# A change to a kernel

A Trainium2 kernel in raw Bass. Each change is traced through the code before it is run; then its result is given, and at the end why.

## The inputs

From the reference program:

~~~python
kernel_name = 'mk_metaformer_d2_conv_nhwc256_r4_c0e1d2'
~~~

The reference program's inputs, by name, type and shape:

~~~text
x: float32 [32, 16, 16, 64]
L0_conv_w1: float32 [3, 3, 64, 64]
L0_conv_b1: float32 [64]
L0_conv_w2: float32 [3, 3, 64, 64]
L0_conv_b2: float32 [64]
L0_ffn_router_w: float32 [8, 64]
L0_ffn_w1: float32 [8, 64, 64]
L0_ffn_b1: float32 [8, 64]
L0_ffn_w2: float32 [8, 64, 64]
L0_ffn_b2: float32 [8, 64]
L1_conv_Wd: float32 [8, 64, 64]
L1_conv_Wc: float32 [64, 512]
L1_conv_bc: float32 [64]
L1_ffn_Wr: float32 [64, 8]
L1_ffn_br: float32 [8]
L1_ffn_W1: float32 [8, 64, 64]
L1_ffn_b1: float32 [8, 64]
L1_ffn_g1: float32 [8, 64]
L1_ffn_be1: float32 [8, 64]
L1_ffn_m1: float32 [8, 64]
L1_ffn_v1: float32 [8, 64]
L1_ffn_W2: float32 [8, 64, 64]
L1_ffn_b2: float32 [8, 64]
L1_ffn_g2: float32 [8, 64]
L1_ffn_be2: float32 [8, 64]
L1_ffn_m2: float32 [8, 64]
L1_ffn_v2: float32 [8, 64]
L1_ffn_Wo: float32 [8, 64, 64]
L1_ffn_bo: float32 [8, 64]
~~~

## The kernel

This version passes the check below. Parts that the changes do not touch are left out, as marked.

~~~python
from contextlib import ExitStack
import concourse.bass as bass
from concourse import mybir
ALU = mybir.AluOpType
ACT = mybir.ActivationFunctionType
AX = mybir.AxisListType
F32 = mybir.dt.float32
F32R = mybir.dt.float32r
P = 128
B, H, W, C = 32, 16, 16, 64
E = 8
T = 4
NP = B // 2
KP = E // 2
CH = P * T
NB = NP // 2
T2 = 2 * T
NG = 4
GP = NP // NG
M = H * W
PADH, PADW = H + 2, W + 2
EPS_C, EPS_T, EPS_BN = 1e-6, 1e-5, 1e-3
ROUNDS = 3
DIRECTIONS = [(0, -1), (1, -1), (1, 0), (1, 1), (0, 1), (-1, 1), (-1, 0), (-1, -1)]
VECS = ["L1_ffn_b1", "L1_ffn_g1", "L1_ffn_be1", "L1_ffn_m1", "L1_ffn_v1",
# ... lines 26 to 32 left out
NROWS = ROW_B1 + E
def wait(eng, sem, value):
    if isinstance(value, int) and value <= 0:
        return
    eng.wait_ge(sem, value)
def rep(ap, axis, n):
    shape = list(ap.shape)
    shape[axis] = n
    return ap.broadcast_to(shape)
def metaformer_kernel(nc, a, out):
    ctx = ExitStack()
    with ctx:
        def sb(name, shape, dt=F32):
            return ctx.enter_context(nc.sbuf_tensor(name, shape, dt))
# ... lines 47 to 51 left out
        bank = [pair[i // 2][:, i % 2, :] for i in range(8)]
        x = sb("x", [P, NP, T * C])
        xn = sb("xn", [P, NP, T * C])
# ... lines 55 to 60 left out
        ident = sb("ident", [P, P])
        same_img = sb("same_img", [P, P])
        half_ident = sb("half_ident", [P, C])
        half_mean = sb("half_mean", [P, P])
# ... lines 65 to 67 left out
        neg_half = sb("neg_half", [P, 16])
        pos_half = sb("pos_half", [P, 16])
        vec_rows = sb("vec_rows", [NROWS, P])
# ... lines 71 to 78 left out
        wd = sb("wd", [P, 4, C])
        wc = sb("wc", [C, 8, C])
        wdT = sb("wdT", [C, 8, 2, C])
        wcT = sb("wcT", [C, 8, C])
        vconv = sb("vconv", [P, 8, C])
# ... lines 84 to 89 left out
        br = sb("br", [P, E])
        bn1 = sb("bn1", [P, 2, KP])
# ... lines 92 to 101 stand in the diff
            sb(name, [P, 2, 16]) for name in ("quarter_var", "half_std", "inv_std", "var_over", "twice_std", "tok_rstd",
                                              "tok_bias", "share_1", "share"))
        xT = sb("xT", [P, 2, 2, CH])
        trace = sb("trace", [P, NP])
        rtrace = sb("rtrace", [P, NP])
        trm = sb("trm", [P, NP])
# ... lines 108 to 113 stand in the diff
        g1 = sb("g1", [P, NP])
        g2 = sb("g2", [P, NP])
        gspread = sb("gspread", [P, NP, C])
        xc = sb("xc", [P, T2, C])
# ... lines 118 to 149 left out
        S = sem
        x_in = [S(f"x_in{g}") for g in range(NG)]
        x_first = [S(f"x_first{half}") for half in range(2)]
        w_gate, w_moe, w_conv, w_ffn, w_vec = S("w_gate"), S("w_moe"), S("w_conv"), S("w_ffn"), S("w_vec")
# ... lines 154 to 165 stand in the diff
        tok_var_over = S("tok_var_over")
        tok_twice_std = S("tok_twice_std")
        tok_rstd_ready = S("tok_rstd_ready")
        tok_bias_ready = S("tok_bias_ready")
        tok_share_1 = S("tok_share_1")
        tok_share = S("tok_share")
        tok_normed_scalar = S("tok_normed_scalar")
        tok_centred_pool = S("tok_centred_pool")
        tok_normed_pool = S("tok_normed_pool")
        rows_T = S("rows_T")
        rows_T_copied = S("rows_T_copied")
        trace_done = S("trace_done")
        trace_ready = S("trace_ready")
        rtrace_ready = S("rtrace_ready")
        trace_scaled = S("trace_scaled")
        root_trace = S("root_trace")
# ... lines 182 to 196 left out
        conv2_tanh = S("conv2_tanh")
        gate_rows_ready = S("gate_rows_ready")
        gate_in_psum = S("gate_in_psum")
        gate_ready = S("gate_ready")
        first_x1 = S("first_x1")
# ... lines 202 to 208 stand in the diff
        moe_normed = S("moe_normed")
        moe_residual = S("moe_residual")
# ... lines 211 to 261 left out
        x_dram = a["x"].rearrange("b h w c -> (b h w c)").rearrange("(i p n) -> p i n", p=P, n=T * C)
        o_dram = out.rearrange("b h w c -> (b h w c)").rearrange("(i p n) -> p i n", p=P, n=T * C)
# ... lines 264 to 270 stand in the diff
        def group(g):
            return slice(GP * g, GP * (g + 1))
        def state(g, n):
            return bank[g][:, 0:GP * (C + 1)].rearrange("p (i c) -> p i c", c=C + 1)[:, :, 0:n]
        block = ctx.enter_context(nc.Block())
        @block.sync
        def _(sp):
# ... lines 278 to 284 stand in the diff
                sp.dma_start(vec_rows[ROW[name]:ROW[name] + KP, :],
                             a[name].rearrange("(k two) h -> k (two h)", two=2)).then_inc(w_vec, 16)
            for half in range(2):
                s = slice(C * half, C * (half + 1))
                sp.dma_start(vec_rows[ROW_GB1:ROW_GB1 + 1, s], a["L0_conv_b1"].rearrange("(a c) -> a c", a=1)).then_inc(w_vec, 16)
                sp.dma_start(vec_rows[ROW_GB2:ROW_GB2 + 1, s], a["L0_conv_b2"].rearrange("(a c) -> a c", a=1)).then_inc(w_vec, 16)
# ... lines 291 to 300 stand in the diff
                sp.dma_start(gw2[s, :], a["L0_conv_w2"][1, 1]).then_inc(w_gate, 16)
            for half in range(2):
                s = slice(C * half, C * (half + 1))
                sp.dma_start(w1f[s, :].rearrange("p (e h) -> p e h", e=E), a["L0_ffn_w1"].rearrange("e c h -> c e h")).then_inc(w_moe, 16)
                sp.dma_start(w2[s, :, :], a["L0_ffn_w2"].rearrange("e h c -> h e c")).then_inc(w_moe, 16)
            for th in range(2):
                for it in range(T):
                    first = T * E * th + it
# ... lines 309 to 334 left out
        W_GATE, W_VEC, W_MOE, W_CONV, W_FFN = 64, 16 * (len(VECS) + 10), 16 * 12, 48, 16 * 12
# ... lines 336 to 344 left out
        def _(pool):
# ... lines 346 to 357 left out
            pool.wait_ge(consts, 15)
            g.memset(same_img[0:C, 0:C], 1.0).then_inc(consts, 1)
            pool.wait_ge(consts, 16)
            g.memset(same_img[C:P, C:P], 1.0).then_inc(consts, 1)
            pool.wait_ge(consts, 17)
            def fill(tile, value, base, pattern):
# ... lines 364 to 405 stand in the diff
                g.tensor_scalar(bn_t[:, 2 * i, :], col("L1_ffn_v" + n), EPS_BN, None, ALU.add).then_inc(bn_step, 1)
            for i in range(2):
                pool.wait_ge(bn_step, i + 1)
                g.tensor_tensor(bn_t[:, 2 * i + 1, :], bn_t[:, 2 * i, :], neg_half[:, 0:KP], ALU.pow).then_inc(bn_pow, 1)
# ... lines 410 to 420 left out
            def moe_x1(b):
# ... lines 422 to 425 left out
                gb = rep(gate[:, 2 * b:2 * b + 2, :].rearrange("p i (o c) -> p i o c", o=1), 2, T)
                g.tensor_tensor(gx, gx, gb, ALU.mult).then_inc(gated, 1)
                pool.wait_ge(gated, b)
                g.tensor_tensor(blk(x, b), blk(x, b), blk(xn, b), ALU.add).then_inc(x1_ready, 1)
# ... lines 430 to 438 stand in the diff
            def moe_sub(b):
# ... lines 440 to 446 stand in the diff
                    return
                pool.wait_ge(moe_centred, b + 1)
# ... lines 449 to 451 left out
                g.tensor_tensor(xnb[:, b % 2].rearrange("p (t i) c -> p t i c", i=2), xc[:, :, :].rearrange("p (i t) c -> p t i c", i=2),
                                rep(rstd[:, 0:T2].rearrange("p (i t o) -> p t i o", i=2, o=1), 3, C), ALU.mult).then_inc(moe_normed, 1)
            def moe_resid(b):
                if b >= NB:
                    return
                pool.wait_ge(moe_normed, b + 1)
                xb = blk(x, b).rearrange("p (i t) c -> p t i c", i=2)
# ... lines 459 to 467 stand in the diff
            moe_mult(2)
            moe_resid(1)
            moe_x1(4)
# ... lines 471 to 510 left out
        def _(dve):
            v = nc.vector
            def over(col, n, c=C):
                return rep(col.rearrange("p (n o) -> p n o", o=1), 2, c)
# ... lines 515 to 564 stand in the diff
                v.tensor_reduce(trace[:, gs], bank[gr][:, COL_TRACE:COL_TRACE + 16].rearrange("p (i t) -> p i t", t=T), AX.X,
                                ALU.add).then_inc(trace_ready, 1)
                dve.wait_ge(trace_ready, gr + 1)
                v.reciprocal(rtrace[:, gs], trace[:, gs]).then_inc(rtrace_ready, 1)
                v.tensor_scalar(trm[:, gs], trace[:, gs], (1.5 ** (ROUNDS + 2) / C) ** 2 / M, None, ALU.mult).then_inc(trace_scaled, 1)
            def normal(gr):
                dve.wait_ge(rtrace_ready, gr + 1)
                dve.wait_ge(gram_done, gr + 1)
                v.tensor_tensor(Pm[:, group(gr), 0:C], state(gr, C), over(rtrace[:, group(gr)], GP), ALU.mult).then_inc(A_ready, 1)
            def take_q(gr, k):
# ... lines 575 to 580 left out
            def take_p(gr, k):
                n = C if k % 2 else C + 1
                dve.wait_ge(ns_cube[gr], k + 1)
                v.scalar_tensor_tensor(out=Pm[:, group(gr), 0:n], in0=state(gr, n), scalar=-THIRD[k], in1=Qm[:, group(gr), 0:n],
                                       op0=ALU.mult, op1=ALU.add).then_inc(ns_p[gr], 1)
            def apply_third(gr):
                gs = group(gr)
                dve.wait_ge(third_vec, gr + 1)
                v.scalar_tensor_tensor(out=cvec[:, gs], in0=bank[gr][:, COL_THIRD:COL_THIRD + GP], scalar=-THIRD[ROUNDS], in1=Qm[:, gs, C],
                                       op0=ALU.mult, op1=ALU.add).then_inc(third_applied, 1)
            def apply_fourth(gr):
# ... lines 592 to 596 left out
                dve.wait_ge(root_trace, gr + 1)
                v.tensor_tensor(yv[:, gs], yh[:, gs], root[:, gs], ALU.mult).then_inc(y_ready, 1)
            def gate_rows(gr):
                gs = group(gr)
                dve.wait_ge(conv2_tanh, gr + 1)
# ... lines 602 to 629 stand in the diff
                dve.wait_ge(moe_centred, b + 1)
                wait(dve, moe_residual, b - 1)
                wait(dve, tok_T, b - 1)
                v.tensor_tensor(xnb[:, u].rearrange("p (t i) c -> p t i c", i=2), xc[:, :, :].rearrange("p (i t) c -> p t i c", i=2),
                                rep(rstd[:, 0:T2].rearrange("p (i t o) -> p t i o", i=2, o=1), 3, C), ALU.mult).then_inc(moe_normed, 1)
            ROUTE = 16
            def route(b, part, ahead=NB):
                base = ROUTE * b
# ... lines 638 to 642 left out
                def step(n, after):
                    dve.wait_ge(route_step, base + after)
                if part == 0:
# ... lines 646 to 652 left out
                    TT(raw1, raw1, rank[:, :], ALU.mult).then_inc(route_step, 1)
                    moe_stat(ahead, 2)
                    step(4, 3)
                    v.tensor_reduce(mx(2), by_e(raw1), AX.X, ALU.max).then_inc(route_step, 1)
# ... lines 657 to 666 stand in the diff
                    wait(dve, route_tanh, b)
                    TT(mx(4), mx(1), mx(0), ALU.subtract).then_inc(route_step, 1)
                    TT(by_e(one2), by_e(tmp), bc(mx(1)), ALU.is_equal).then_inc(route_step, 1)
# ... lines 670 to 679 stand in the diff
                    TT(diff, one2, one1[:, :], ALU.subtract).then_inc(route_step, 1)
                    TT(both[:, :], one1[:, :], one2, ALU.add).then_inc(route_step, 1)
                if part == 2:
# ... lines 683 to 728 left out
            def scale_f2():
                dve.wait_ge(s2_spread, 1)
                dve.wait_ge(w_ffn, W_FFN)
                for j in range(2):
                    s2 = bank[6][halves(j), :].rearrange("p (k n) -> p k n", n=P)[:, :, halves(j)]
                    v.tensor_tensor(f2[halves(j), :, :], f2[halves(j), :, :], s2, ALU.mult).then_inc(f2_scaled, 1)
            def x1_gated(b):
                dve.wait_ge(gate_ready, 1)
                gx = blk(xn, 0).rearrange("p (i t) c -> p i t c", t=T)
                gb = rep(gate[:, 0:2, :].rearrange("p i (o c) -> p i o c", o=1), 2, T)
                v.tensor_tensor(gx, gx, gb, ALU.mult).then_inc(first_x1, 1)
            def x1_added(b):
# ... lines 741 to 819 stand in the diff
                flat = b2sel[halves(half), :, :, :].rearrange("p k s e -> p (k s e)")
                step = 2 * E + 2
                for part in range(2):
                    first = E * part + half
                    v.tensor_copy(flat[:, first:first + (KP - 1) * step + 1:step], bn2[halves(half), 1, :]).then_inc(b2_sel, 1)
# ... lines 825 to 833 stand in the diff
            for b in range(NB - 1):
                if b == 0:
                    route(1, 2)
# ... lines 837 to 845 left out
                if b + 2 < NB:
                    route(b + 2, 0, b + 4)
# ... lines 848 to 855 stand in the diff
            moe_scale(b, 1)
# ... lines 857 to 937 left out
        def _(act_e):
            s = nc.scalar
            def half_std_of(gr):
                act_e.wait_ge(tok_quarter_var, gr + 1)
                wait(act_e, tok_twice_std, gr - 1)
                s.activation(half_std[:, gr % 2, :], quarter_var[:, gr % 2, :], ACT.Sqrt).then_inc(tok_half_std, 1)
            def tok_norm(gr):
                act_e.wait_ge(tok_bias_ready, gr + 1)
                xg = x[:, group(gr), :].rearrange("p i (t c) -> p (i t) c", c=C)
# ... lines 947 to 951 left out
            def rows_copy(gr):
                wait(act_e, gram_done, gr - 1)
                for c in range(2):
                    act_e.wait_ge(rows_T, 2 * gr + c + 1)
                    s.activation(xT[:, gr % 2, c, :], bank[4 + c][:, :], ACT.Copy).then_inc(rows_T_copied, 1)
            def gate_relu(gr):
                act_e.wait_ge(conv1_done, gr + 1)
                act_e.wait_ge(cols_ready, 1)
                s.activation(g1[:, group(gr)], bank[gr][:, COL_C1:COL_C1 + GP], ACT.Relu, bias=cols[:, ROW_GB1:ROW_GB1 + 1]).then_inc(conv1_relu, 1)
            def gate_tanh(gr):
                act_e.wait_ge(conv2_done, gr + 1)
                act_e.wait_ge(cols_ready, 2)
                s.activation(g2[:, group(gr)], bank[gr][:, COL_C2:COL_C2 + GP], ACT.Tanh, scale=0.5, bias=half_gb2[:, 0:1]).then_inc(conv2_tanh, 1)
            def gate_out(gr):
                act_e.wait_ge(gate_in_psum, gr + 1)
                s.activation(gate[:, group(gr), :].rearrange("p i c -> p (i c)"), bank[4 + gr % 2][:, 0:GP * C], ACT.Copy).then_inc(gate_ready, 1)
# ... lines 968 to 1004 stand in the diff
                s.activation(xs[:, b % 3, :], bank[6], ACT.Copy).then_inc(tok_T_copied, 1)
            def tanh(b):
                act_e.wait_ge(route_step, 16 * b + 8)
                wait(act_e, route_step, 16 * (b - 1) + 15)
                s.activation(m12[:, 5, :], m12[:, 4, :], ACT.Tanh, scale=0.5).then_inc(route_tanh, 1)
            def c_copy(b):
                act_e.wait_ge(c_T, b + 1)
                wait(act_e, c_written, 16 * (b - 1))
                wait(act_e, second_done, KP * (b - 2) + 1)
                s.activation(cT[:, b % 2, :], bank[7][0:T2 * E, P:2 * P], ACT.Copy, scale=0.5).then_inc(c_copied, 1)
# ... lines 1015 to 1018 left out
            def gelu(b, k):
# ... lines 1020 to 1045 left out
                last.then_inc(conv_copied, 1)
            def ffn_in(b):
# ... lines 1048 to 1064 stand in the diff
                    evac_x(b + 2)
                if b == NB - 1:
# ... lines 1067 to 1121 left out
        def _(pe):
            t = nc.tensor
            def traces(gr):
                pe.wait_ge(tok_share, gr + 1)
                t.matmul(bank[gr][:, COL_TRACE:COL_TRACE + 16], same_img[:, :], share[:, gr % 2, :], start=True, stop=True).then_inc(trace_done, 1)
            def rows_out(gr):
# ... lines 1128 to 1134 left out
            def gram(gr):
# ... lines 1136 to 1143 left out
            def square(gr, k):
# ... lines 1145 to 1154 left out
            def cube(gr, k):
# ... lines 1156 to 1162 left out
            def third(gr):
# ... lines 1164 to 1169 left out
            def fourth(gr):
# ... lines 1171 to 1176 left out
            def gate_conv1(gr):
                pe.wait_ge(y_ready, gr + 1)
                pe.wait_ge(w_gate, W_GATE)
                for j in range(2):
                    last = t.matmul(bank[gr][halves(j), COL_C1:COL_C1 + GP], gw1[halves(j), :], yv[halves(j), group(gr)], start=True, stop=True)
                last.then_inc(conv1_done, 1)
            def gate_conv2(gr):
                pe.wait_ge(conv1_relu, gr + 1)
                for j in range(2):
                    last = t.matmul(bank[gr][halves(j), COL_C2:COL_C2 + GP], gw2[halves(j), :], g1[halves(j), group(gr)], start=True, stop=True)
                last.then_inc(conv2_done, 1)
            def gate_spread(gr):
                pe.wait_ge(gate_rows_ready, gr + 1)
                wait(pe, gate_ready, gr - 1)
# ... lines 1191 to 1271 stand in the diff
                wait(pe, moe_added, b - 3)
                for j in range(T):
                    last = t.transpose(bank[6][:, P * j:P * (j + 1)], xnb[:, b % 2, 2 * j:2 * j + 2, :].rearrange("p i c -> p (i c)"), ident[:, :])
                last.then_inc(tok_T, 1)
            def moe_logits(b):
# ... lines 1277 to 1282 left out
            def moe_c(b):
                pe.wait_ge(route_step, 16 * (b + 1))
                t.transpose(bank[7][0:T2 * E, P:2 * P], cw[:, :], ident[:, :]).then_inc(c_T, 1)
            def moe_first(b, k):
# ... lines 1287 to 1347 left out
            def mix_conv(b):
# ... lines 1349 to 1352 left out
                rows = [xp[halves(i), b % 2].rearrange("p r j w -> p (r j) w") for i in range(2)]
# ... lines 1354 to 1360 left out
            def mix_back(b):
# ... lines 1362 to 1364 left out
                for i in range(2):
                    for u in range(2):
                        last = t.transpose(o[:, i, u], cvs[:, b % 2, i, u, :], ident[:, :])
# ... lines 1368 to 1390 stand in the diff
                    moe_second(b - 1, 2)
                if b + 2 < NB:
                    moe_x(b + 2)
# ... lines 1394 to 1550 left out
    for i, (shape, dtype) in enumerate(_OUTS):
# ... lines 1552 to 1557 left out
~~~

## The check

Each version is built for the chip and then run in the instruction-level simulator with its race detector on. The run must end, and the outputs must be finite and agree with the reference within bounds. A version can fail by a data race, a semaphore race, a deadlock, NaN or inf, wrong values, a read of memory that it has not written, or a refusal by the build. The simulator fills memory that was never written with NaN and refuses most reads of bytes that still belong to an earlier tile.

## Change 1, to the kernel above

~~~diff
--- before.py
+++ after.py
@@ -92,10 +92,10 @@
         bn2 = sb("bn2", [P, 3, KP])
         bn_t = sb("bn_t", [P, 4, KP])
         neg_shift2 = sb("neg_shift2", [P, KP, 2])
-        stats2 = sb("stats", [P, 2, 16, 6])
-        stats = stats2[:, 0]
-        mv2 = sb("mv", [P, 2, 16, 2])
-        mv = mv2[:, 0]
+        tok_two = sb("tok_two", [P, 2, 8, 6])
+        tok_moments = tok_two[:, :, :, :].rearrange("p u n (s v) -> p u (n s) v", v=3)
+        moe_two = sb("moe_two", [P, 2, T, 6])
+        moe_moments = moe_two[:, :, :, :].rearrange("p u n (s v) -> p u (n s) v", v=3)
         veps = sb("veps", [P, 16])
         rstd = sb("rstd", [P, 16])
         quarter_var, half_std, inv_std, var_over, twice_std, tok_rstd, tok_bias, share_1, share = (
@@ -108,6 +108,7 @@
         root = sb("root", [P, NP])
         Pm = sb("Pm", [P, NP, C + 1])
         Qm = sb("Qm", [P, NP, C + 1])
+        gelu_warm = sb("gelu_warm", [P, 1])
         cvec = sb("cvec", [P, NP])
         yh = sb("yh", [P, NP])
         yv = sb("yv", [P, NP])
@@ -154,12 +155,11 @@
         consts, consts_v, zeroed = S("consts"), S("consts_v"), S("zeroed")
         vecs_ready, cols_ready = S("vecs_ready"), S("cols_ready")
         neg_shift_dup = S("neg_shift_dup")
-        w_hi, router_ready, f2_scaled, b2_sel = (S(n) for n in ("w_hi", "router_ready", "f2_scaled", "b2_sel"))
+        w_hi, router_ready, f2_scaled, b2_sel, gelu_table = (S(n) for n in ("w_hi", "router_ready", "f2_scaled", "b2_sel", "gelu_table"))
         own_zero = S("own_zero")
         bn_step, bn_pow, s2_spread = S("bn_step"), S("bn_pow"), S("s2_spread")
         conv_wT, conv_wTs, conv_v, conv_vs = S("conv_wT"), S("conv_wTs"), S("conv_v"), S("conv_vs")
-        tok_slot_stats = S("tok_slot_stats")
-        tok_mean_var = S("tok_mean_var")
+        tok_stats_taken = S("tok_stats_taken")
         tok_quarter_var = S("tok_quarter_var")
         tok_half_std = S("tok_half_std")
         tok_inv_std = S("tok_inv_std")
@@ -202,7 +202,6 @@
         gated = S("gated")
         x1_ready = S("x1_ready")
         moe_slot_stats = S("moe_slot_stats")
-        moe_mean_var = S("moe_mean_var")
         moe_var_eps = S("moe_var_eps")
         moe_rstd_ready = S("moe_rstd_ready")
         moe_centred = S("moe_centred")
@@ -264,7 +263,8 @@
         def blk(t, b):
             return t[:, bass.ds(2 * b, 2), :].rearrange("p i (t c) -> p (i t) c", c=C)
         COL_TRACE, COL_THIRD, COL_FOURTH, COL_C1, COL_C2 = 272, 288, 292, 296, 300
-        SCALAR_SLOTS = 10
+        SCALAR_SLOTS = 8
+        MEAN, SQUARES = 1, 2
         THIRD = [2.25 ** k / 3.0 for k in range(ROUNDS + 2)]
         def halves(j):
             return slice(C * j, C * (j + 1))
@@ -278,7 +278,12 @@
             for half in range(2):
                 first = slice(GP // 2 * half, GP // 2 * (half + 1))
                 sp.dma_start(x[:, first, :], x_dram[:, first, :]).then_inc(x_first[half], 16)
-            for g in range(1, NG):
+            sp.dma_start(x[:, GP:2 * GP, :], x_dram[:, GP:2 * GP, :]).then_inc(x_in[1], 16)
+            for half in range(2):
+                s = slice(C * half, C * (half + 1))
+                sp.dma_start(wd[s, :, :], a["L1_conv_Wd"].rearrange("(k two) c e -> two c k e", two=2)[half]).then_inc(w_conv, 16)
+            sp.dma_start(wc[:, :, :], a["L1_conv_Wc"].rearrange("o (d e) -> o d e", d=8)).then_inc(w_conv, 16)
+            for g in range(2, NG):
                 sp.dma_start(x[:, GP * g:GP * (g + 1), :], x_dram[:, GP * g:GP * (g + 1), :]).then_inc(x_in[g], 16)
             sp.wait_ge(zeroed, 2)
             for name in VECS:
@@ -291,10 +296,6 @@
                 sp.dma_start(vec_rows[ROW_ROUTER:ROW_B1, s], a["L0_ffn_router_w"]).then_inc(w_vec, 16)
                 sp.dma_start(vec_rows[ROW_B1:NROWS, s], a["L0_ffn_b1"]).then_inc(w_vec, 16)
                 sp.dma_start(vec_rows[ROW_BC:ROW_BC + 1, s], a["L1_conv_bc"].rearrange("(a c) -> a c", a=1)).then_inc(w_vec, 16)
-            for half in range(2):
-                s = slice(C * half, C * (half + 1))
-                sp.dma_start(wd[s, :, :], a["L1_conv_Wd"].rearrange("(k two) c e -> two c k e", two=2)[half]).then_inc(w_conv, 16)
-            sp.dma_start(wc[:, :, :], a["L1_conv_Wc"].rearrange("o (d e) -> o d e", d=8)).then_inc(w_conv, 16)
             for half in range(2):
                 s = slice(C * half, C * (half + 1))
                 sp.dma_start(gw1[s, :], a["L0_conv_w1"][1, 1]).then_inc(w_gate, 16)
@@ -364,42 +365,61 @@
                 return g.affine_select(out=tile, in_=tile, compare_op=ALU.not_equal, fill=value, base=base,
                                        pattern=pattern, channel_multiplier=1)
             fill(ident[:, :], 1.0, 0, [[-1, P]]).then_inc(consts, 1)
-            n = 18
-            for tile, value, step in ((half_ident, 0.5, (0, -C)), (half_mean, 1.0 / B, (0, -C, C))):
-                for base in step:
-                    pool.wait_ge(consts, n)
-                    fill(tile[:, :], value, base, [[-1, tile.shape[1]]]).then_inc(consts, 1)
-                    n += 1
+            for n, base in ((18, 0), (19, -C)):
+                pool.wait_ge(consts, n)
+                fill(half_ident[:, :], 0.5, base, [[-1, C]]).then_inc(consts, 1)
+            pool.wait_ge(zeroed, 2)
+            def tok_sub_pool(gr):
+                slots = slice(SCALAR_SLOTS, 16)
+                rows = x[:, group(gr), :].rearrange("p i (t c) -> p (i t) c", c=C)[:, slots, :]
+                normed = xn[:, group(gr), :].rearrange("p i (t c) -> p (i t) c", c=C)[:, slots, :]
+                over = lambda col: rep(col.rearrange("p (n o) -> p n o", o=1), 2, C)
+                pool.wait_ge(tok_stats_taken, 8 * (gr + 1))
+                g.tensor_tensor(normed, rows, over(tok_moments[:, gr % 2, slots, MEAN]), ALU.subtract).then_inc(tok_centred_pool, 1)
+            def tok_mult_pool(gr):
+                slots = slice(SCALAR_SLOTS, 16)
+                normed = xn[:, group(gr), :].rearrange("p i (t c) -> p (i t) c", c=C)[:, slots, :]
+                pool.wait_ge(tok_centred_pool, gr + 1)
+                pool.wait_ge(tok_rstd_ready, gr + 1)
+                g.tensor_tensor(normed, normed, rep(tok_rstd[:, gr % 2, slots].rearrange("p (n o) -> p n o", o=1), 2, C),
+                                ALU.mult).then_inc(tok_normed_pool, 1)
+            def tok_shares(gr):
+                u = gr % 2
+                pool.wait_ge(tok_rstd_ready, gr + 1)
+                g.tensor_tensor(share_1[:, u, :], tok_moments[:, u, :, SQUARES], tok_rstd[:, u, :], ALU.mult).then_inc(tok_share_1, 1)
+                pool.wait_ge(tok_share_1, gr + 1)
+                wait(pool, trace_done, gr - 1)
+                g.tensor_tensor(share[:, u, :], share_1[:, u, :], tok_rstd[:, u, :], ALU.mult).then_inc(tok_share, 1)
+            def root_of_trace(gr):
+                pool.wait_ge(trace_scaled, gr + 1)
+                g.tensor_tensor(root[:, group(gr)], trm[:, group(gr)], pos_half[:, 0:GP], ALU.pow).then_inc(root_trace, 1)
+            tok_sub_pool(0)
+            tok_mult_pool(0)
+            tok_shares(0)
+            tok_sub_pool(1)
+            tok_mult_pool(1)
+            tok_shares(1)
+            root_of_trace(0)
+            tok_sub_pool(2)
+            tok_mult_pool(2)
+            tok_shares(2)
+            tok_sub_pool(3)
+            tok_mult_pool(3)
+            tok_shares(3)
+            root_of_trace(1)
+            n = 20
+            for base in (0, -C, C):
+                pool.wait_ge(consts, n)
+                fill(half_mean[:, :], 1.0 / B, base, [[-1, P]]).then_inc(consts, 1)
+                n += 1
             for base in (0, -E):
                 pool.wait_ge(consts, n)
                 fill(sel_f[:, :, :].rearrange("p k (u h) -> p k u h", u=2), 1.0, base, [[-2, KP], [-1, 2], [0, C]]).then_inc(consts, 1)
                 n += 1
-            pool.wait_ge(zeroed, 2)
-            def tok_norm_pool(gr):
-                slots = slice(SCALAR_SLOTS, 16)
-                rows = x[:, group(gr), :].rearrange("p i (t c) -> p (i t) c", c=C)[:, slots, :]
-                normed = xn[:, group(gr), :].rearrange("p i (t c) -> p (i t) c", c=C)[:, slots, :]
-                over = lambda col: rep(col.rearrange("p (n o) -> p n o", o=1), 2, C)
-                pool.wait_ge(tok_mean_var, gr + 1)
-                g.tensor_tensor(normed, rows, over(mv2[:, gr % 2, slots, 0]), ALU.subtract).then_inc(tok_centred_pool, 1)
-                pool.wait_ge(tok_centred_pool, gr + 1)
-                pool.wait_ge(tok_rstd_ready, gr + 1)
-                g.tensor_tensor(normed, normed, over(tok_rstd[:, gr % 2, slots]), ALU.mult).then_inc(tok_normed_pool, 1)
-            def root_of_trace(gr):
-                pool.wait_ge(trace_scaled, gr + 1)
-                g.tensor_tensor(root[:, group(gr)], trm[:, group(gr)], pos_half[:, 0:GP], ALU.pow).then_inc(root_trace, 1)
-            tok_norm_pool(0)
-            tok_norm_pool(1)
-            root_of_trace(0)
-            tok_norm_pool(2)
-            root_of_trace(1)
-            tok_norm_pool(3)
             g.memset(xp[:, :, :, :, :], 0.0).then_inc(consts_v, 1)
             g.memset(router[:, :, :], 0.0).then_inc(consts_v, 1)
             g.memset(fsum[:, :, :], 0.0).then_inc(consts_v, 1)
             pool.wait_ge(consts_v, 3)
-            root_of_trace(2)
-            root_of_trace(3)
             pool.wait_ge(cols_ready, 1)
             col = lambda name: cols[:, ROW[name]:ROW[name] + KP]
             for i, n in enumerate("12"):
@@ -430,9 +450,9 @@
             def moe_rstd(b):
                 if b >= NB:
                     return
-                pool.wait_ge(moe_mean_var, b + 1)
+                pool.wait_ge(moe_slot_stats, T * (b + 1))
                 wait(pool, moe_rstd_ready, b)
-                g.tensor_scalar(veps[:, 0:T2], mv[:, 0:T2, 1], EPS_T, None, ALU.add).then_inc(moe_var_eps, 1)
+                g.tensor_scalar(veps[:, 0:T2], moe_moments[:, b % 2, :, SQUARES], 1.0 / C, EPS_T, ALU.mult, ALU.add).then_inc(moe_var_eps, 1)
                 pool.wait_ge(moe_var_eps, b + 1)
                 wait(pool, moe_normed, b)
                 g.tensor_tensor(rstd[:, 0:T2], veps[:, 0:T2], neg_half[:, 0:T2], ALU.pow).then_inc(moe_rstd_ready, 1)
@@ -440,7 +460,7 @@
                 if b >= NB:
                     return
                 pool.wait_ge(moe_normed, b)
-                g.tensor_tensor(xc[:, :, :], blk(x, b), rep(mv[:, 0:T2, 0].rearrange("p (n o) -> p n o", o=1), 2, C),
+                g.tensor_tensor(xc[:, :, :], blk(x, b), rep(moe_moments[:, b % 2, :, MEAN].rearrange("p (n o) -> p n o", o=1), 2, C),
                                 ALU.subtract).then_inc(moe_centred, 1)
             def moe_mult(b):
                 if b >= NB:
@@ -459,9 +479,11 @@
                 g.tensor_tensor(xb, xb, xnb[:, b % 2].rearrange("p (t i) c -> p t i c", i=2), ALU.add).then_inc(moe_residual, 1)
             moe_x1(1)
             moe_rstd(0)
-            moe_x1(2)
+            root_of_trace(2)
+            root_of_trace(3)
             moe_rstd(1)
             moe_resid(0)
+            moe_x1(2)
             moe_x1(3)
             moe_rstd(2)
             moe_sub(2)
@@ -515,50 +537,54 @@
             v.memset(Pm[:, :, C:C + 1], 1.0).then_inc(ones_set, 1)
             v.memset(b2sel[:, :, :, :], 0.0).then_inc(own_zero, 1)
             def tok_stats(gr, first, last):
-                if gr >= NG:
-                    return
                 if first == 0:
                     dve.wait_ge(x_in[gr] if gr else x_first[0], 16)
-                    wait(dve, tok_mean_var, gr - 1)
-                xg = x[:, group(gr), :].rearrange("p i (t c) -> p (i t) c", c=C)
-                for t in range(first, last):
-                    if gr == 0 and t == 8:
+                    wait(dve, tok_quarter_var, gr - 1)
+                    wait(dve, tok_centred_pool, gr - 1)
+                    wait(dve, tok_bias_ready, gr - 1)
+                    wait(dve, tok_share_1, gr - 1)
+                xg = x[:, group(gr), :].rearrange("p i (n s c) -> p (i n) c s", s=2, c=C)
+                for n in range(first, last):
+                    if gr == 0 and n == 4:
                         dve.wait_ge(x_first[1], 16)
-                    v.bn_stats(stats2[:, gr % 2, t, :], xg[:, t, :]).then_inc(tok_slot_stats, 1)
-            def tok_aggr(gr):
-                dve.wait_ge(tok_slot_stats, 16 * (gr + 1))
-                wait(dve, tok_share, gr - 1)
-                wait(dve, tok_centred_pool, gr - 1)
-                for t in range(16):
-                    last = v.bn_aggr(mv2[:, gr % 2, t, :], stats2[:, gr % 2, t, :])
-                last.then_inc(tok_mean_var, 1)
-                dve.wait_ge(tok_mean_var, gr + 1)
-                v.tensor_scalar(quarter_var[:, gr % 2, :], mv2[:, gr % 2, :, 1], EPS_C, 0.25, ALU.add, ALU.mult).then_inc(tok_quarter_var, 1)
-            def tok_chain(gr, first=0):
+                    v.bn_stats(tok_two[:, gr % 2, n, :], xg[:, n]).then_inc(tok_stats_taken, 1)
+            def tok_var(gr):
+                u = gr % 2
+                dve.wait_ge(tok_stats_taken, 8 * (gr + 1))
+                wait(dve, tok_half_std, gr - 1)
+                wait(dve, tok_var_over, gr - 1)
+                v.tensor_scalar(quarter_var[:, u, :], tok_moments[:, u, :, SQUARES], 0.25 / C, 0.25 * EPS_C, ALU.mult,
+                                ALU.add).then_inc(tok_quarter_var, 1)
+            def tok_inverse(gr, ahead=None):
                 u = gr % 2
                 dve.wait_ge(tok_half_std, gr + 1)
                 v.reciprocal(inv_std[:, u, :], half_std[:, u, :]).then_inc(tok_inv_std, 1)
-                tok_stats(gr + 1, first, first + 1)
+                if ahead is not None:
+                    tok_stats(gr + 1, ahead, ahead + 1)
                 dve.wait_ge(tok_inv_std, gr + 1)
                 v.tensor_tensor(var_over[:, u, :], quarter_var[:, u, :], inv_std[:, u, :], ALU.mult).then_inc(tok_var_over, 1)
-                tok_stats(gr + 1, first + 1, first + 2)
+            def tok_mean_std(gr, ahead=None):
+                u = gr % 2
                 dve.wait_ge(tok_var_over, gr + 1)
                 v.tensor_tensor(twice_std[:, u, :], var_over[:, u, :], half_std[:, u, :], ALU.add).then_inc(tok_twice_std, 1)
-                tok_stats(gr + 1, first + 2, first + 3)
+                if ahead is not None:
+                    tok_stats(gr + 1, ahead, ahead + 1)
                 dve.wait_ge(tok_twice_std, gr + 1)
                 wait(dve, tok_normed_pool, gr - 1)
                 wait(dve, tok_normed_scalar, gr - 1)
+                wait(dve, tok_share, gr - 1)
                 v.reciprocal(tok_rstd[:, u, :], twice_std[:, u, :]).then_inc(tok_rstd_ready, 1)
-                tok_stats(gr + 1, first + 3, first + 4)
+            def tok_biases(gr):
+                u = gr % 2
                 dve.wait_ge(tok_rstd_ready, gr + 1)
-                v.scalar_tensor_tensor(out=tok_bias[:, u, :], in0=mv2[:, u, :, 0], scalar=-1.0, in1=tok_rstd[:, u, :],
+                v.scalar_tensor_tensor(out=tok_bias[:, u, :], in0=tok_moments[:, u, :, MEAN], scalar=-1.0, in1=tok_rstd[:, u, :],
                                        op0=ALU.mult, op1=ALU.mult).then_inc(tok_bias_ready, 1)
-                v.scalar_tensor_tensor(out=share_1[:, u, :], in0=mv2[:, u, :, 1], scalar=float(C), in1=tok_rstd[:, u, :],
-                                       op0=ALU.mult, op1=ALU.mult).then_inc(tok_share_1, 1)
-                tok_stats(gr + 1, first + 4, first + 5)
-                dve.wait_ge(tok_share_1, gr + 1)
-                wait(dve, trace_done, gr - 1)
-                v.tensor_tensor(share[:, u, :], share_1[:, u, :], tok_rstd[:, u, :], ALU.mult).then_inc(tok_share, 1)
+            def tok_chain(gr, ahead):
+                tok_inverse(gr, ahead)
+                tok_stats(gr + 1, ahead + 1, ahead + 2)
+                tok_mean_std(gr, ahead + 2)
+                tok_stats(gr + 1, ahead + 3, ahead + 4)
+                tok_biases(gr)
             def traces(gr):
                 gs = group(gr)
                 dve.wait_ge(trace_done, gr + 1)
@@ -602,28 +628,22 @@
                 v.scalar_tensor_tensor(out=gspread[:, gs, :], in0=over(g2[:, gs], GP), scalar=1.0,
                                        in1=rep(half_ident[:, :].rearrange("p (o c) -> p o c", o=1), 1, GP),
                                        op0=ALU.add, op1=ALU.mult).then_inc(gate_rows_ready, 1)
-            def moe_stat(b, t):
+            def moe_stat(b, n):
                 if b >= NB:
                     return
-                if t == 0:
+                if n == 0:
                     wait(dve, x1_ready, b)
-                    wait(dve, moe_mean_var, b)
-                v.bn_stats(stats[:, t, :], blk(x, b)[:, t, :]).then_inc(moe_slot_stats, 1)
-            def moe_aggr(b):
-                dve.wait_ge(moe_slot_stats, T2 * (b + 1))
-                wait(dve, moe_var_eps, b)
-                wait(dve, moe_centred, b)
-                for t in range(T2):
-                    last = v.bn_aggr(mv[:, t, :], stats[:, t, :])
-                last.then_inc(moe_mean_var, 1)
+                    wait(dve, moe_var_eps, b - 1)
+                    wait(dve, moe_centred, b - 1)
+                two = blk(x, b).rearrange("p (n s) c -> p n c s", s=2)[:, n]
+                v.bn_stats(moe_two[:, b % 2, n, :], two).then_inc(moe_slot_stats, 1)
             def moe_stats(b):
-                for t in range(T2):
-                    moe_stat(b, t)
-                moe_aggr(b)
+                for n in range(T):
+                    moe_stat(b, n)
             def moe_sub(b):
-                dve.wait_ge(moe_mean_var, b + 1)
+                dve.wait_ge(moe_slot_stats, T * (b + 1))
                 wait(dve, moe_normed, b)
-                v.tensor_tensor(xc[:, :, :], blk(x, b), over(mv[:, 0:T2, 0], T2), ALU.subtract).then_inc(moe_centred, 1)
+                v.tensor_tensor(xc[:, :, :], blk(x, b), over(moe_moments[:, b % 2, :, MEAN], T2), ALU.subtract).then_inc(moe_centred, 1)
             def moe_mult(b):
                 u = b % 2
                 dve.wait_ge(moe_rstd_ready, b + 1)
@@ -657,10 +677,8 @@
                     moe_stat(ahead, 3)
                     step(5, 4)
                     TT(by_e(one1[:, :]), by_e(raw1), bc(mx(2)), ALU.is_equal).then_inc(route_step, 1)
-                    moe_stat(ahead, 4)
                     step(6, 5)
                     v.scalar_tensor_tensor(out=tmp, in0=one1[:, :], scalar=-3.0e38, in1=lg, op0=ALU.mult, op1=ALU.add).then_inc(route_step, 1)
-                    moe_stat(ahead, 5)
                     step(7, 6)
                     v.tensor_reduce(mx(1), by_e(tmp), AX.X, ALU.max).then_inc(route_step, 1)
                     step(8, 7)
@@ -670,10 +688,8 @@
                 if part == 1:
                     step(10, 9)
                     TT(one2, one2, rank[:, :], ALU.mult).then_inc(route_step, 1)
-                    moe_stat(ahead, 6)
                     step(11, 10)
                     v.tensor_reduce(mx(3), by_e(one2), AX.X, ALU.max).then_inc(route_step, 1)
-                    moe_stat(ahead, 7)
                     step(12, 11)
                     TT(by_e(one2), by_e(one2), bc(mx(3)), ALU.is_equal).then_inc(route_step, 1)
                     step(13, 12)
@@ -741,79 +757,85 @@
                 dve.wait_ge(first_x1, 1)
                 v.tensor_tensor(blk(x, 0), blk(x, 0), blk(xn, 0), ALU.add).then_inc(first_x1, 1)
                 dve.wait_ge(first_x1, 2)
-            tok_stats(0, 0, 16)
-            tok_aggr(0)
-            tok_stats(1, 0, 6)
-            tok_chain(0, 6)
-            tok_stats(1, 11, 16)
-            tok_aggr(1)
-            tok_stats(2, 0, 6)
-            tok_chain(1, 6)
-            tok_stats(2, 11, 16)
+            tok_stats(0, 0, 8)
+            tok_var(0)
+            tok_stats(1, 0, 3)
+            tok_chain(0, 3)
+            tok_stats(1, 7, 8)
+            tok_var(1)
+            tok_stats(2, 0, 3)
             traces(0)
-            tok_aggr(2)
+            tok_chain(1, 3)
+            tok_stats(2, 7, 8)
+            tok_var(2)
             dve.wait_ge(ones_set, 1)
             normal(0)
-            tok_stats(3, 0, 6)
-            tok_chain(2, 6)
+            tok_stats(3, 0, 3)
+            traces(1)
             take_q(0, 0)
-            tok_stats(3, 11, 16)
-            tok_aggr(3)
-            traces(1)
+            tok_chain(2, 3)
+            tok_stats(3, 7, 8)
+            tok_var(3)
             take_p(0, 0)
+            tok_inverse(3)
+            take_q(0, 1)
+            tok_mean_std(3)
             normal(1)
-            tok_chain(3)
-            take_q(0, 1)
+            tok_biases(3)
+            take_p(0, 1)
             take_q(1, 0)
-            take_p(0, 1)
+            take_q(0, 2)
             take_p(1, 0)
-            take_q(0, 2)
+            take_p(0, 2)
             take_q(1, 1)
+            take_q(0, 3)
+            take_p(1, 1)
+            apply_third(0)
             traces(2)
-            take_p(0, 2)
-            take_p(1, 1)
+            take_q(1, 2)
+            apply_fourth(0)
+            traces(3)
+            take_p(1, 2)
             normal(2)
-            take_q(0, 3)
-            take_q(1, 2)
-            apply_third(0)
-            take_p(1, 2)
-            apply_fourth(0)
+            gate_rows(0)
             take_q(1, 3)
-            traces(3)
+            normal(3)
             apply_third(1)
-            normal(3)
+            take_q(2, 0)
             apply_fourth(1)
-            gate_rows(0)
-            take_q(2, 0)
+            x1_gated(0)
+            take_q(3, 0)
+            x1_added(0)
+            take_p(2, 0)
+            moe_stats(0)
             gate_rows(1)
-            take_q(3, 0)
-            take_p(2, 0)
-            x1_gated(0)
             take_p(3, 0)
+            moe_sub(0)
+            scale_f2()
             take_q(2, 1)
-            x1_added(0)
+            moe_mult(0)
             take_q(3, 1)
             take_p(2, 1)
+            moe_stats(1)
             take_p(3, 1)
-            scale_f2()
-            moe_stats(0)
             take_q(2, 2)
+            route(0, 0)
             take_q(3, 2)
-            moe_sub(0)
             take_p(2, 2)
+            route(0, 1)
             take_p(3, 2)
             take_q(2, 3)
+            route(0, 2)
             take_q(3, 3)
             apply_third(2)
+            moe_sub(1)
             apply_third(3)
             apply_fourth(2)
+            moe_mult(1)
             apply_fourth(3)
-            moe_mult(0)
+            moe_stats(2)
             gate_rows(2)
             gate_rows(3)
-            moe_stats(1)
-            moe_sub(1)
-            moe_mult(1)
             dve.wait_ge(bn_step, 11)
             dve.wait_ge(own_zero, 1)
             for half in range(2):
@@ -825,9 +847,6 @@
             for half in range(2):
                 for two in range(2):
                     v.tensor_copy(neg_shift2[halves(half), :, two], bn2[halves(two), 2, :]).then_inc(neg_shift_dup, 1)
-            for part in range(3):
-                route(0, part)
-            moe_stats(2)
             for part in range(2):
                 route(1, part)
             moe_stats(3)
@@ -848,8 +867,6 @@
                 moe_scale(b, 3)
                 if b + 2 < NB:
                     route(b + 2, 1, b + 4)
-                if b + 4 < NB:
-                    moe_aggr(b + 4)
             b = NB - 1
             moe_scale(b, 0)
             ln_vars(0, 0)
@@ -968,37 +985,38 @@
             half_std_of(0)
             tok_norm(0)
             half_std_of(1)
+            act_e.wait_ge(conv_wT, 1)
+            s.activation(wdT[:, :, 0, :], bank[6][0:C, :].rearrange("p (d c) -> p d c", d=8), ACT.Copy).then_inc(conv_wTs, 1)
             rows_copy(0)
             tok_norm(1)
             half_std_of(2)
+            act_e.wait_ge(conv_wT, 2)
+            s.activation(wcT[:, :, :].rearrange("p d c -> p (d c)"), bank[7][0:C, :], ACT.Copy).then_inc(conv_wTs, 1)
             rows_copy(1)
+            s.activation(wdT[:, :, 1, :], bank[6][0:C, :].rearrange("p (d c) -> p d c", d=8), ACT.Copy).then_inc(conv_wTs, 1)
+            tok_norm(2)
+            half_std_of(3)
+            tok_norm(3)
+            s.activation(gelu_warm[:, :], neg_half[:, 0:1], ACT.Gelu).then_inc(gelu_table, 1)
+            act_e.wait_ge(conv_v, 1)
+            s.activation(vconv[:, :, :], bank[7][:, :].rearrange("p (d o) -> p d o", d=8), ACT.Copy).then_inc(conv_vs, 1)
+            rows_copy(2)
             act_e.wait_ge(vecs_ready, 1)
             s.activation(cols[:, :], bank[7][:, 0:NROWS], ACT.Copy).then_inc(cols_ready, 1)
             act_e.wait_ge(cols_ready, 1)
             s.activation(half_gb2[:, :], cols[:, ROW_GB2:ROW_GB2 + 1], ACT.Copy, scale=0.5).then_inc(cols_ready, 1)
-            tok_norm(2)
-            half_std_of(3)
-            act_e.wait_ge(conv_wT, 1)
-            s.activation(wdT[:, :, 0, :], bank[6][0:C, :].rearrange("p (d c) -> p d c", d=8), ACT.Copy).then_inc(conv_wTs, 1)
-            rows_copy(2)
-            tok_norm(3)
-            s.activation(wdT[:, :, 1, :], bank[6][0:C, :].rearrange("p (d c) -> p d c", d=8), ACT.Copy).then_inc(conv_wTs, 1)
             rows_copy(3)
-            act_e.wait_ge(conv_wT, 2)
-            s.activation(wcT[:, :, :].rearrange("p d c -> p (d c)"), bank[7][0:C, :], ACT.Copy).then_inc(conv_wTs, 1)
+            gate_relu(0)
+            gate_tanh(0)
             act_e.wait_ge(consts_v, 2)
             for i in range(2):
                 s.activation(router[halves(i), i, :], cols[halves(i), ROW_ROUTER:ROW_B1], ACT.Copy).then_inc(router_ready, 1)
-            act_e.wait_ge(consts, 24)
+            gate_out(0)
+            act_e.wait_ge(consts, 25)
             s.activation(sel[:, :, :], sel_f[:, :, :], ACT.Copy).then_inc(w_hi, 1)
-            gate_relu(0)
-            gate_tanh(0)
             gate_relu(1)
             gate_tanh(1)
-            gate_out(0)
             gate_out(1)
-            act_e.wait_ge(conv_v, 1)
-            s.activation(vconv[:, :, :], bank[7][:, :].rearrange("p (d o) -> p d o", d=8), ACT.Copy).then_inc(conv_vs, 1)
             def evac_x(b):
                 act_e.wait_ge(tok_T, b + 1)
                 wait(act_e, hidden_done, KP * (b - 2))
@@ -1048,17 +1066,19 @@
                 act_e.wait_ge(ffn_T, b + 1)
                 s.activation(xs_ffn[:, b, :], bank[2 + b % 2][:, :], ACT.Copy).then_inc(ffn_T_copied, 1)
             evac_x(0)
+            tanh(0)
+            c_copy(0)
+            gelu(0, 0)
+            evac_x(1)
             gate_relu(2)
             gate_relu(3)
             gate_tanh(2)
             gate_tanh(3)
             gate_out(2)
             gate_out(3)
-            evac_x(1)
-            tanh(0)
-            c_copy(0)
             for b in range(NB):
-                gelu(b, 0)
+                if b:
+                    gelu(b, 0)
                 if b == 0:
                     tanh(1)
                 if b + 2 < NB:
@@ -1191,81 +1211,72 @@
                 pe.wait_ge(rows_T_copied, 2 * NG)
                 t.matmul(bank[4 + gr % 2][:, 0:GP * C], same_img[:, :], gspread[:, group(gr), :].rearrange("p i c -> p (i c)"),
                          start=True, stop=True).then_inc(gate_in_psum, 1)
-            pe.wait_ge(consts, 24)
-            pe.wait_ge(w_vec, W_VEC)
-            t.transpose(bank[7][:, 0:NROWS], vec_rows[:, :], ident[0:NROWS, 0:NROWS]).then_inc(vecs_ready, 1)
-            traces(0)
-            rows_out(0)
-            traces(1)
-            gram(0)
-            rows_out(1)
-            square(0, 0)
+            pe.wait_ge(consts, 18)
             pe.wait_ge(w_conv, W_CONV)
             for k in range(4):
                 last = t.transpose(bank[6][0:C, P * k:P * (k + 1)], wd[:, k, :], ident[:, :])
             last.then_inc(conv_wT, 1)
-            traces(2)
-            gram(1)
-            cube(0, 0)
-            square(1, 0)
-            square(0, 1)
-            rows_out(2)
-            cube(1, 0)
-            cube(0, 1)
-            pe.wait_ge(cols_ready, 1)
             for d in range(8):
                 last = t.transpose(bank[7][0:C, C * d:C * (d + 1)], wc[:, d, :], ident[0:C, 0:C])
             last.then_inc(conv_wT, 1)
-            square(1, 1)
-            square(0, 2)
-            traces(3)
-            gram(2)
-            cube(1, 1)
-            cube(0, 2)
-            rows_out(3)
-            square(1, 2)
-            square(0, 3)
-            cube(1, 2)
-            third(0)
-            square(1, 3)
-            fourth(0)
-            gram(3)
-            third(1)
-            gate_conv1(0)
-            fourth(1)
-            gate_conv2(0)
-            square(2, 0)
-            gate_conv1(1)
-            square(3, 0)
-            gate_conv2(1)
-            gate_spread(0)
-            cube(2, 0)
-            gate_spread(1)
-            cube(3, 0)
+            traces(0)
+            rows_out(0)
+            gram(0)
+            traces(1)
+            square(0, 0)
+            rows_out(1)
+            cube(0, 0)
+            square(0, 1)
+            gram(1)
+            cube(0, 1)
             pe.wait_ge(conv_wTs, 3)
             for d in range(8):
                 last = t.matmul(bank[7][:, C * d:C * (d + 1)],
                                 wdT[:, d, :, :].rearrange("p o c -> p (o c)"),
                                 wcT[:, d, :], start=True, stop=True)
             last.then_inc(conv_v, 1)
+            square(1, 0)
+            square(0, 2)
+            cube(1, 0)
+            cube(0, 2)
+            pe.wait_ge(w_vec, W_VEC)
+            pe.wait_ge(conv_vs, 1)
+            t.transpose(bank[7][:, 0:NROWS], vec_rows[:, :], ident[0:NROWS, 0:NROWS]).then_inc(vecs_ready, 1)
+            rows_out(2)
+            square(1, 1)
+            square(0, 3)
+            cube(1, 1)
+            third(0)
+            traces(2)
+            traces(3)
+            rows_out(3)
+            square(1, 2)
+            fourth(0)
+            cube(1, 2)
+            gate_conv1(0)
+            gram(2)
+            gate_conv2(0)
+            square(1, 3)
+            gram(3)
+            gate_spread(0)
+            third(1)
+            square(2, 0)
+            fourth(1)
+            square(3, 0)
+            gate_conv1(1)
+            cube(2, 0)
+            gate_conv2(1)
+            cube(3, 0)
             square(2, 1)
-            square(3, 1)
+            gate_spread(1)
             pe.wait_ge(bn_step, 10)
             for k in range(KP):
                 last = t.transpose(bank[6][:, P * k:P * (k + 1)], rep(bn2[:, 0, k:k + 1], 1, P), ident[:, :])
             last.then_inc(s2_spread, 1)
+            square(3, 1)
             cube(2, 1)
             cube(3, 1)
             square(2, 2)
-            square(3, 2)
-            cube(2, 2)
-            cube(3, 2)
-            square(2, 3)
-            square(3, 3)
-            third(2)
-            third(3)
-            fourth(2)
-            fourth(3)
             def moe_x(b):
                 pe.wait_ge(moe_normed, b + 1)
                 wait(pe, tok_T_copied, b)
@@ -1368,23 +1379,33 @@
                 last.then_inc(mix_back_done, 1)
             pe.wait_ge(f2_scaled, 2)
             moe_x(0)
+            pe.wait_ge(cols_ready, 2)
+            pe.wait_ge(router_ready, 2)
+            moe_logits(0)
+            square(3, 2)
+            cube(2, 2)
+            pe.wait_ge(w_moe, W_MOE)
+            pe.wait_ge(conv2_tanh, 2)
+            moe_first(0, 0)
+            cube(3, 2)
+            square(2, 3)
+            moe_c(0)
+            square(3, 3)
+            third(2)
+            third(3)
+            moe_x(1)
+            fourth(2)
+            fourth(3)
             gate_conv1(2)
             gate_conv1(3)
             gate_conv2(2)
             gate_conv2(3)
-            pe.wait_ge(conv_vs, 1)
-            pe.wait_ge(router_ready, 2)
-            moe_logits(0)
+            moe_logits(1)
             gate_spread(2)
             gate_spread(3)
-            moe_x(1)
-            pe.wait_ge(w_moe, W_MOE)
             pe.wait_ge(conv2_tanh, 4)
-            moe_first(0, 0)
             moe_first(0, 1)
             pe.wait_ge(gate_ready, 4)
-            moe_c(0)
-            moe_logits(1)
             for b in range(NB):
                 if b:
                     moe_first(b, 0)
~~~

### Trace

1. Hunks in order.
 - Statistics buffers become `tok_two` [P,2,8,6] and `moe_two` [P,2,4,6], viewed as `tok_moments` and `moe_moments`.
 - `gelu_warm` and `gelu_table` are new. `tok_slot_stats`, `tok_mean_var` and `moe_mean_var` go. `SCALAR_SLOTS` goes from 10 to 8; `MEAN, SQUARES = 1, 2`.
 - SP: `wd` and `wc` load earlier (`w_conv`).
 - Pool: token work is split into sub, mult and shares, the `half_mean` and `sel_f` fills move later, and the MoE helpers use the new statistics.
 - DVE: `tok_*` and `moe_stat` are rewritten, and the main sequence is reordered.
 - ACT: the conv copies (banks 6, 7), `cols`, gates and `evac_x`/`tanh`/`c_copy`/`gelu` are reordered.
 - PE: conv transposes go first, `vec_rows` later, and MoE block 0 mixes with groups 2 and 3.

2. Is the two-row bn_stats indexed correctly? Input `"p i (n s c) -> p (i n) c s"` interleaves two rows, so even elements are row s=0 and odd ones s=1. The six outputs viewed as `(s v)`, v=3, give slot 2n+s. Group 0, n=3 gives slots 6 and 7, matching `(i t)`. The Trainium skill does not say what the six values are; taken as count, mean and sum of squared deviations, `0.25 / C, 0.25 * EPS_C` equals the old (var+eps)/4, and the share drops `float(C)` consistently.

3. Are the `tok_two` slots reused safely? gr=2 rewrites u=0. Its readers are `quarter_var`, the Pool subtract, `tok_bias` and `share_1`. `tok_stats(2,...)` waits for 1 on `tok_quarter_var`, `tok_centred_pool`, `tok_bias_ready` and `tok_share_1`. For `tok_rstd`, `tok_mean_std(2)` waits for `tok_normed_pool`, `tok_normed_scalar` and `tok_share` at 1. All readers are covered. For `moe_two`, `moe_stats(2)` waits for `moe_var_eps` 1 and `moe_centred` 1, which are block 0's two readers.

4. Do the `consts` numbers fit? `ident` takes it from 17 to 18, `half_ident` to 20, `half_mean` to 23, `sel_f` to 25. PE's wait for 18 covers `ident` and `same_img`. ACT's `consts, 25` covers both `sel_f` fills. `half_mean` is finished before Pool's wait for 23, ahead of `bn_step`, which PE awaits at 10. `half_ident`'s last fill has no direct wait before `gate_rows(0)`; the path is `root_trace`, an increment by a later Pool instruction. Each Q7 core is strict FIFO and an instruction completes when all eight cores are done, by the Trainium skill's "GPSIMD Engine Reference" and "TensorE: Matmul & The Clock Gate" pages. That gives the order.

5. Banks 6 and 7. `wd` goes to bank 6 and `wc` to bank 7, then three copies raise `conv_wTs` to 3. PE waits for 3 before overwriting bank 7 with the conv product; `pe.wait_ge(conv_vs, 1)` precedes the `vec_rows` transpose. `scale_f2` reads bank 6, and `pe.wait_ge(f2_scaled, 2)` precedes `moe_x(0)`. `gelu_warm` reads `neg_half`, set before `ident`; ACT has passed `conv_wT`, which PE raised after `consts` 18.

6. Do the front queues progress? DVE `traces(0)` needs PE `traces(0)`, which needs `tok_share` 1 from Pool, which needs `tok_rstd_ready` 1 from `tok_chain(0)`: earlier on DVE. `normal(0)` needs `gram(0)`, which needs `rows_copy(0)`; ACT reaches it after `conv_wT` 1. `tok_inverse(3)` needs `half_std_of(3)`, after `rows_copy(1)` and `tok_norm(2)`; `tok_biases(2)` is already done. PE's wait for `conv_vs` needs ACT past `tok_norm(3)`, which needs `tok_biases(3)`; DVE issues that before `take_p(0, 1)`, and its predecessor `normal(1)` needs PE `gram(1)`, earlier on PE. This part moves.

7. Middle. `gate_rows(0)` needs `gate_conv2(0)`, `gate_relu(0)` and `gate_tanh(0)`; ACT reaches them after `rows_copy(3)`. PE reaches `gate_spread(0)` after `gram(3)`. `scale_f2` needs `s2_spread`, which PE issues after `gate_spread(1)`; DVE's `gate_rows(1)` precedes `scale_f2`. Pool issues `root_of_trace(2)` and `(3)` before `moe_rstd(1)`, and `trace_scaled` 4 is already there. These close.

8. Tail of the mixed section. PE reads: `moe_x(0)`, `moe_logits(0)`, `square(3, 2)`, `cube(2, 2)`, `moe_first(0, 0)`, `cube(3, 2)`, `square(2, 3)`, `moe_c(0)`, `square(3, 3)`, `third(2)`, `third(3)`, `moe_x(1)`, `fourth(2)`, `fourth(3)`. DVE reads: `take_q(2, 2)`, `route(0, 0)`, `take_q(3, 2)`, `take_p(2, 2)`, `route(0, 1)`, `take_p(3, 2)`, `take_q(2, 3)`, `route(0, 2)`, `take_q(3, 3)`, `apply_third(2)`, `moe_sub(1)`, `apply_third(3)`, `apply_fourth(2)`, `moe_mult(1)`, `apply_fourth(3)`. `moe_c(0)` needs `route_step` 16 from `route(0, 2)`, after `take_q(2, 3)`, whose square PE has issued: this pair is in step.

9. Is `moe_x(1)` in step? It opens with `pe.wait_ge(moe_normed, b + 1)`, so it needs 2. `moe_normed` is raised once per `moe_mult`. DVE's `moe_mult(0)` gives 1; the second comes from DVE's `moe_mult(1)`, placed after `apply_fourth(2)`. `apply_fourth(2)` takes the fourth matmul's result for group 2, produced by PE's `fourth(2)`, which stands behind `moe_x(1)`. So PE waits on DVE and DVE on PE.

10. Could another increment bring `moe_normed` to 2? Pool's first `moe_mult` is `moe_mult(2)`, after `moe_rstd(2)`, which waits `moe_slot_stats, T * (b + 1)` = 12. Only 8 exist until DVE's `moe_stats(2)`, behind `apply_fourth(3)`. Pool cannot help. The opening lines of `apply_fourth`, where its wait would stand, are left out. Its printed counterpart `apply_third` waits `third_vec, gr + 1` before reading its PSUM column, and `apply_fourth` must likewise await the fourth product to compute `yv`.

11. Remaining places. `moe_first(0, 0)` now runs after `conv2_tanh` 2, while groups 2 and 3 hold banks 2 and 3; its output bank is left out. ACT's `evac_x(1)` waits for `tok_T` 2, which `moe_x(1)` never raises, so ACT halts there too, before `gate_relu(2)`.

12. The statistics, slot reuse and bank 6/7 handovers hold. The cycle `moe_x(1)` → `moe_normed` 2 → `moe_mult(1)` → `apply_fourth(2)` → `fourth(2)` → `moe_x(1)` is fixed by queue order on every schedule, with the one unseen link being the wait inside `apply_fourth`. The expected failure is a deadlock.

Verdict before the run: it deadlocks (chance of passing: 4 in 100).

### Result

The version deadlocked.

~~~text
DeadlockException: Deadlock detected!
simulate(): machine quiescent with 7 timeline(s) still parked — deadlock:
  Core 0: PL waits for DVE, DVE waits for PE, PE waits for PL.
  The program has branches, so an instruction said to be still to come may never run.
  Core 0: PL is stuck at I-420 (EventSemaphore, just before kernel.py:455): moe_slot_stats (Sem184) is 8 and must be >= 12. DVE I-916 (BNStats, kernel.py:639) would add 1, but comes 9 instructions after I-901, where DVE is stuck; 23 more instructions would add to it.
  Core 0: DVE is stuck at I-901 (TensorScalarPtr, kernel.py:620): fourth_vec (Sem171) is 2 and must be >= 3. PE I-2847 (Matmult, kernel.py:1194) would add 1, but comes 12 instructions after I-2834, where PE is stuck; 1 more instruction would add to it.
  Core 0: PE is stuck at I-2834 (EventSemaphore, just before kernel.py:1285): moe_normed (Sem188) is 1 and must be >= 2. PL I-431 (TensorTensor, kernel.py:472) would add 1, but comes 7 instructions after I-420, where PL is stuck; 6 more instructions would add to it.
  Core 0: SP is stuck at I-121 (DMACopy, kernel.py:323): c_copied (Sem197) is 1 and must be >= 2. ACT I-1885 (Activation, kernel.py:1032) would add 1, but comes 16 instructions after I-1859, where ACT is stuck; 6 more instructions would add to it.
  Core 0: ACT is stuck at I-1859 (Activation, kernel.py:1023): tok_T (Sem190) is 1 and must be >= 2. PE I-2838 (Matmult, kernel.py:1285) would add 1, but comes 4 instructions after I-2834, where PE is stuck; 6 more instructions would add to it.
~~~

## Trying a fix

Step 9 found this fault. DVE I-901 is `apply_fourth(2)`, with `fourth_vec` 2 of 3; PE I-2834 is the wait of `moe_x(1)`, with `moe_normed` 1 of 2. A repair must issue DVE's `moe_mult(1)` before `apply_fourth(2)`, which keeps the early `moe_x(1)`.

~~~diff
--- before.py
+++ after.py
@@ -831,6 +831,6 @@
             moe_sub(1)
             apply_third(3)
+            moe_mult(1)
             apply_fourth(2)
-            moe_mult(1)
             apply_fourth(3)
             moe_stats(2)
~~~

`moe_mult(1)` needs `moe_centred` 2 from `moe_sub(1)`, earlier on DVE, and `moe_rstd_ready` 2 from Pool, whose statistics are already complete. It then raises `moe_normed` to 2, so PE passes `moe_x(1)` and reaches `fourth(2)`, and ACT passes `evac_x(1)`. No count changes. The risk is a second fault in the part never reached, such as a bank handover in a left-out line or the late `gate_spread(2)`. The printed orders there close, so a pass is likely. Chance of passing: 78 in 100.

The patched version passed the check.

The pass confirms that this swap breaks the cycle and that the rest of the reordered section ends with right values; the patched version was not run on a chip. It cures the fault with no added wait and keeps the early `moe_x(1)`. It gives up `apply_fourth(2)` ahead of `moe_mult(1)` and of Pool's `moe_rstd(1)`. "must issue" is false: PE's `moe_x(1)` after `fourth(3)` would also break the cycle, by the printed orders.

## Why change 1 failed

The rule, from the queue orders and the message, is that a wait must not stand ahead, on its own queue, of work that its incrementer needs. Before the change, PE issued `moe_x(1)` after `fourth(3)` and `gate_spread(3)`, and DVE issued `moe_mult(1)` after `gate_rows(3)`, so neither stood in the other's way. The message draws the ring as PE, Pool, DVE, because it names Pool's I-431 as an instruction that would raise `moe_normed`. That is a later block's `moe_mult`, held behind `moe_stats(2)` on DVE. The increment due first is that of DVE's `moe_mult(1)`, which stands behind I-901, and moving it alone made the version pass.

A chip would hang too (not run): the Trainium skill's TensorE page keeps matmuls in program order, and its hang page names unsatisfiable semaphore waits.

The trace in hindsight. Step 9 decided it, with step 10 excluding Pool. The unseen wait inside `apply_fourth`, guessed from `apply_third`, is confirmed by the message, and so are step 10's count and step 11's `tok_T` halt. Step 2's reading of the six `bn_stats` values was an assumption; the patched version keeps that arithmetic and agreed with the reference. Step 5's "set before `ident`" for `neg_half` rests on left-out lines; the patched version raised no race there, which supports it without showing the lines.

To carry over. When an engine's in-order instruction list is re-interleaved, check each wait that moved and each wait whose incrementing instruction moved. The increments that bring the count up must not depend, by queue order or by waits, directly or through a third engine, on work that the waiting engine issues later.
